# A change to a kernel

A Trainium2 kernel in raw Bass. Each change is traced through the code before it is run; then its result is given, and at the end why.

## The inputs

From the reference program:

~~~python
kernel_name = 'mk_cond_seq_d2_seqx_r4_9dc53d'
~~~

The reference program's inputs, by name, type and shape:

~~~text
x: float32 [2, 1024, 256]
cond_1024: float32 [2, 256]
pos_S: int32 [1024]
L0_cond_Wm: float32 [256, 1536]
L0_cond_bm: float32 [1536]
L0_cond_Lam_re: float32 [64]
L0_cond_Lam_im: float32 [64]
L0_cond_B_re: float32 [64, 256]
L0_cond_B_im: float32 [64, 256]
L0_cond_C_re: float32 [256, 64]
L0_cond_C_im: float32 [256, 64]
L0_cond_D_diag: float32 [256]
L0_cond_log_step: float32 [64]
L0_cond_Wc: float32 [256, 512]
L0_cond_bc: float32 [512]
L0_cond_W1: float32 [256, 1024]
L0_cond_b1: float32 [1024]
L0_cond_W2: float32 [1024, 256]
L0_cond_b2: float32 [256]
L1_cond_adaln_w: float32 [256, 1536]
L1_cond_adaln_b: float32 [1536]
L1_cond_qkv_w: float32 [256, 768]
L1_cond_lnq_w: float32 [16]
L1_cond_lnk_w: float32 [16]
L1_cond_proj_w: float32 [256, 256]
L1_cond_proj_b: float32 [256]
L1_cond_w1_w: float32 [256, 704]
L1_cond_w3_w: float32 [256, 704]
L1_cond_w2_w: float32 [704, 256]
~~~

## The kernel

This version passes the check below. Parts that the changes do not touch are left out, as marked.

~~~python
from contextlib import ExitStack
import numpy as np
import concourse.bass as bass
from concourse import mybir
F32 = mybir.dt.float32
BF16 = mybir.dt.bfloat16
I32 = mybir.dt.int32
ACT = mybir.ActivationFunctionType
ALU = mybir.AluOpType
AX = mybir.AxisListType
B, T, D = 2, 1024, 256
P = 128
CH = 512
HC = T // CH
NCH = B * HC
TT = CH // P
NT = T // P
KD = D // P
S = 64
F = 4 * D
FC = F // P
NH, DH = 16, 16
HM = 704
MC = (HM + P - 1) // P
HMP = MC * P
QP = 4
QD = 4
NQ = NH // QD
SP_ROWS = 6 * DH
ST_ROWS = SP_ROWS + 3
LN_EPS, RMS_EPS = 1e-5, 1e-6
MAGIC = 12582912.0
INV2PI = float(np.float32(1.0 / (2 * np.pi)))
TWO_PI_HI = 6.28125
TWO_PI_LO = float(np.float32(2 * np.pi - 6.28125))
LN2_HI = 0.693359375
LN2_LO = float(np.float32(np.log(2.0) - 0.693359375))
def build(nc, A):
    es = ExitStack()
    with es:
        def sb(name, shape, dt=F32):
            return es.enter_context(nc.sbuf_tensor(name, shape, dt))
        def sem(name):
            return es.enter_context(nc.semaphore(name))
        P01, P23, P45, P67 = [es.enter_context(nc.psum_tensor(n, [P, 2 * CH], F32)) for n in ("P01", "P23", "P45", "P67")]
        x_tok = sb("x_tok", [P, B * NT, D])
        xn = sb("xn", [P, TT, D])
# ... lines 48 to 62 left out
        scal = sb("scal", [P, 8, KD, B])
        SH_A, SC_A, SC_FF, SH_FF, SH_MSA, SC_MSA, SH_MLP, SC_MLP = range(8)
        tmp = [sb(f"tmp{q}", [P, 2, D]) for q in range(2)]
        qnm = sb("qnm", [P, 5, 2 * NH])
        bn6 = sb("bn6", [P, TT, 6])
        mv = sb("mv", [P, TT, 2])
        nrm = sb("nrm", [P, 5, TT])
        ropeA = sb("ropeA", [P, NT, 2, DH])
        ropeB = sb("ropeB", [P, NT, 2, DH])
        v_tok = sb("v_tok", [P, NT, D])
# ... lines 73 to 78 left out
        def carve(base, at, shape, dt=F32):
            n = int(np.prod(shape[1:])) * (2 if dt == BF16 else 4) // 4
            ap = base[0:shape[0], at:at + n]
            if dt != F32:
                ap = ap.bitcast(dt)
            if len(shape) == 3:
                ap = ap.rearrange("p (a b) -> p a b", a=shape[1])
            if len(shape) == 4:
                ap = ap.rearrange("p (a b c) -> p a b c", a=shape[1], b=shape[2])
            return ap, at + n
# ... lines 89 to 97 left out
        sq, at = carve(work, at, [P, 2, CH])
# ... lines 99 to 139 left out
        lnw, at = carve(sreg, at, [P, 2, DH])
# ... lines 141 to 167 left out
        ones_set = sem("ones_set")
        consts = sem("consts")
# ... lines 170 to 185 left out
        u_ready = sem("u_ready")
        u_used = sem("u_used")
        out_ready = sem("out_ready")
        out_used = sem("out_used")
        x_upd = sem("x_upd")
        nstep = sem("nstep")
        sstep = sem("sstep")
        bu_ready = sem("bu_ready")
        z_ready = sem("z_ready")
# ... lines 195 to 198 left out
        sq_ready = sem("sq_ready")
        qn_done = sem("qn_done")
        v_copied = sem("v_copied")
        rope_done = sem("rope_done")
        qnstep = sem("qnstep")
        qsstep = sem("qsstep")
        part_ready = sem("part_ready")
        split_act = sem("split_act")
# ... lines 207 to 224 left out
        SCAN_STEPS = 5
        START = {id(q): 2 for q in (tr_ready, u_used, out_ready, u_ready, stk_act, v_copied,
# ... lines 227 to 230 left out
        def start(eng, *sems):
            for q in sems:
                eng.sem_inc(q, START[id(q)])
        def reach(eng, q, n):
            eng.wait_ge(q, n + START.get(id(q), 0))
        class Steps:
            def __init__(self, eng, s, base=0):
                self.eng, self.s, self.base, self.n = eng, s, base, 0
            def __call__(self, ins):
                ins.then_inc(self.s, 1)
                self.n += 1
            def wait(self):
                reach(self.eng, self.s, self.base + self.n)
        PRE_COPIES = 2 + B * KD + 1 + 3
        LN_STEPS, RMS_STEPS = 21, 22
        QN_STEPS, QS_STEPS = 14, 2
        SHIFT_STEPS = 6
        MAXIMA = QD * NT * HC
        WITH_SHIFT, WITH_OUT = MAXIMA + 1, 2
        A_BATCH = WITH_SHIFT * NQ + WITH_OUT * NQ
        def shift_at(b, m):
            return A_BATCH * b + WITH_SHIFT * 2 + (WITH_SHIFT + WITH_OUT) * (m - 1)
        def before(b, n):
            return shift_at(b, n)
        def entries(u, with_out, with_max):
            todo = []
            if with_max:
                first = [0]
                for w in range(QD * NT):
                    first.append(min(MAXIMA, first[-1] + 2 + (w % 4 == 2)))
                todo = [("max", k) for k in range(first[u], first[u + 1])]
            if with_out and u in (8, 12):
                todo.insert(1, ("out", (u - 8) // 4))
            if with_max and u == 30:
                todo.append(("shift", 0))
            return todo
        def settle(eng):
            eng.sem_inc(passed, 1)
        def tok(c):
            return bass.ds(TT * c, TT)
# ... lines 271 to 273 left out
        def _(sp):
            d = sp.dma_start
            start(sp, shift_dma)
            for i, n in enumerate(("L0_cond_log_step", "L0_cond_Lam_re", "L0_cond_Lam_im")):
                for z in range(2):
                    d(prm[z * S:(z + 1) * S, (2, 0, 1)[i]:(2, 0, 1)[i] + 1], A[n].unsqueeze(1)).then_inc(ld_prm, 16)
            for k in range(KD):
                d(condT[:, k, :], A["cond_1024"][:, k * P:(k + 1) * P].rearrange("b p -> p b")).then_inc(ld_cond, 16)
            def load_x(c):
                d(x_tok[:, tok(c), :], A["x"].rearrange("(t p) d -> p t d", p=P)[:, tok(c), :]).then_inc(ld_x0 if c == 0 else ld_x, 16)
            d(bias22[:, 0:10], A["L0_cond_bm"][0:10 * P].rearrange("(m p) -> p m", p=P)).then_inc(ld_mod, 16)
            d(row_gate[:, 0, :], A["L0_cond_bm"][2 * D:3 * D].partition_broadcast(P)).then_inc(ld_mod, 16)
            d(w_mod, A["L0_cond_Wm"].rearrange("(k p) n -> p k n", p=P)).then_inc(ld_mod, 16)
            for z, (top, bot) in enumerate((("re", "im"), ("im", "re"))):
                d(b_nat[0:S, z, :], A[f"L0_cond_B_{top}"]).then_inc(ld_s5, 16)
                d(b_nat[S:P, z, :], A[f"L0_cond_B_{bot}"]).then_inc(ld_s5, 16)
                d(c_nat[:, z, :, 0:S], A[f"L0_cond_C_{top}"].rearrange("(k p) s -> p k s", p=P)).then_inc(ld_s5, 16)
                d(c_nat[:, z, :, S:P], A[f"L0_cond_C_{bot}"].rearrange("(k p) s -> p k s", p=P)).then_inc(ld_s5, 16)
            d(d_vec, A["L0_cond_D_diag"].rearrange("(k p) -> p k", p=P)).then_inc(ld_s5, 16)
            d(w_cond, A["L0_cond_Wc"].rearrange("(k p) n -> p k n", p=P)).then_inc(ld_adaln, 16)
            d(w_ada, A["L1_cond_adaln_w"].rearrange("(k p) n -> p k n", p=P)).then_inc(ld_adaln, 16)
            load_x(0)
            for i, (n, lo) in enumerate((("L0_cond_bm", 5), ("L1_cond_adaln_b", 2), ("L1_cond_adaln_b", 5))):
                d(row_gate[:, 1 + i, :], A[n][lo * D:(lo + 1) * D].partition_broadcast(P)).then_inc(ld_adaln, 16)
            for n, first, lo in (("L0_cond_bc", 0, 10), ("L1_cond_adaln_b", 0, 14), ("L1_cond_adaln_b", 6, 18)):
                d(bias22[:, lo:lo + 4], A[n][first * P:(first + 4) * P].rearrange("(m p) -> p m", p=P)).then_inc(ld_adaln, 16)
            for c in range(1, NCH):
                load_x(c)
            d(w_ff1[:, :, :], A["L0_cond_W1"].rearrange("(k p) n -> p k n", p=P)).then_inc(ld_ffn, 16)
            d(w_ff2[:, :, :], A["L0_cond_W2"].rearrange("(k p) n -> p k n", p=P)).then_inc(ld_ffn, 16)
            d(b_ff1[:, :], A["L0_cond_b1"].rearrange("(m p) -> p m", p=P)).then_inc(ld_ffn, 16)
            d(w_qkv[:, :, :], A["L1_cond_qkv_w"].rearrange("(k p) n -> p k n", p=P)).then_inc(ld_blk, 16)
            d(w_proj[:, :, :], A["L1_cond_proj_w"].rearrange("(k p) n -> p k n", p=P)).then_inc(ld_blk, 16)
            d(w_g1[:, :, 0:HM], A["L1_cond_w1_w"].rearrange("(k p) n -> p k n", p=P)).then_inc(ld_blk, 16)
            d(w_g3[:, :, 0:HM], A["L1_cond_w3_w"].rearrange("(k p) n -> p k n", p=P)).then_inc(ld_blk, 16)
            full = HM // P
            d(w_g2[:, 0:full, :], A["L1_cond_w2_w"][0:full * P].rearrange("(k p) n -> p k n", p=P)).then_inc(ld_blk, 16)
            d(w_g2[0:HM - full * P, full, :], A["L1_cond_w2_w"][full * P:HM]).then_inc(ld_blk, 16)
            sp.wait_ge(rows_split, 1)
            sp.wait_ge(consts, 13)
            for i in range(3):
                d(bias_rows[i:i + 1, :, :].rearrange("p a d -> p (a d)"), row_hml[:, i, :]).then_inc(ld_rows, 16)
            def send_shift(b, m, at):
                reach(sp, bank_used, at)
                for s in range(3):
                    dst = q_st[SP_ROWS + s:SP_ROWS + s + 1, bass.ds(QD * m, QD), :].rearrange("s h (t q) -> s (h t) q", q=P)
                    d(dst, shiftT[QD * NT * s:QD * NT * (s + 1), :]).then_inc(shift_dma, 16)
            with sp.Fori(0, B) as b:
                send_shift(b, 0, A_BATCH * b + WITH_SHIFT)
                with sp.Fori(0, NQ - 1) as n:
                    send_shift(b, n + 1, shift_at(b, n + 1))
                for h in range(HC):
                    c = HC * b + h
                    reach(sp, x_upd, 2 * (4 + 4 * b + 2 + h + 1))
                    d(A["out"].rearrange("(t p) d -> p t d", p=P)[:, tok(c), :], x_tok[:, tok(c), :]).then_inc(st_out, 16)
            sp.wait_ge(st_out, 16 * B * HC)
        @block.gpsimd
        def _(pool):
            d = pool.dma_start
            start(pool, rope_done)
            g = nc.gpsimd
            g.iota(scr1.bitcast(I32), pattern=[[1, T]], base=0, channel_multiplier=0).then_inc(consts, 1)
            pool.wait_ge(consts, 1)
            g.tensor_copy(iota, scr1.bitcast(I32)).then_inc(consts, 1)
            pool.wait_ge(consts, 2)
            g.memset(ident[:, :], 0.0).then_inc(consts, 1)
            pool.wait_ge(consts, 3)
            g.affine_select(out=ident[:, :], in_=ident[:, :], compare_op=ALU.not_equal, fill=1.0,
                            base=0, pattern=[[-1, P]], channel_multiplier=1).then_inc(consts, 1)
            pool.wait_ge(consts, 4)
            g.tensor_copy(ident_bf[:, :], ident[:, :]).then_inc(consts, 1)
            g.memset(ones_row[:, :], 1.0).then_inc(consts, 1)
            d(pos_i.bitcast(I32), A["pos_S"].rearrange("(t p) -> p t", p=P)).then_inc(ld_late, 16)
            d(lnw[:, 0, :], A["L1_cond_lnq_w"].partition_broadcast(P)).then_inc(ld_late, 16)
            d(lnw[:, 1, :], A["L1_cond_lnk_w"].partition_broadcast(P)).then_inc(ld_late, 16)
            d(row_in[:, 0, :], A["L0_cond_b2"].unsqueeze(0)).then_inc(ld_late, 16)
            d(row_in[:, 1, :], A["L1_cond_proj_b"].unsqueeze(0)).then_inc(ld_late, 16)
            g.memset(w_g1[:, :, HM:HMP], 0.0).then_inc(consts, 1)
            g.memset(w_g3[:, :, HM:HMP], 0.0).then_inc(consts, 1)
            pool.wait_ge(consts, 8)
            g.memset(w_g2[HM - (MC - 1) * P:P, MC - 1, :], 0.0).then_inc(consts, 1)
            pool.wait_ge(consts, 9)
            g.memset(bias_rows[:, :, :], 0.0).then_inc(consts, 1)
            g.memset(ones_bf[:, :], 1.0).then_inc(consts, 1)
            g.memset(v_quad[:, :, :, :], 0.0).then_inc(consts, 1)
            pool.wait_ge(consts, 12)
            g.memset(v_quad[:, :, :, DH:DH + 1], 1.0).then_inc(consts, 1)
            pre = Steps(pool, pool_pre)
            def ts(out, in0, s1, s2, op0, op1=None):
                pre(g.tensor_scalar(out, in0, s1, s2, op0) if op1 is None else g.tensor_scalar(out, in0, s1, s2, op0, op1))
                pre.wait()
            def tt(out, a, b, op):
                pre(g.tensor_tensor(out=out, in0=a, in1=b, op=op))
                pre.wait()
            def cp(out, a):
                pre(g.tensor_copy(out, a))
                pre.wait()
            M, AD, SU = ALU.mult, ALU.add, ALU.subtract
            pool.wait_ge(ld_late, 16 * 5)
            for i in range(8):
                f = float(np.float32(1.0) / np.float32(10000.0 ** (i / 8)))
# ... lines 375 to 379 left out
            def reduce_angle(out, a, s):
                ts(s, a, INV2PI, MAGIC, M, AD)
                ts(s, s, MAGIC, None, SU)
                ts(ang[:, 4, :], s, -TWO_PI_HI, None, M)
                tt(out, ang[:, 4, :], a, AD)
                ts(ang[:, 4, :], s, -TWO_PI_LO, None, M)
                tt(out, ang[:, 4, :], out, AD)
# ... lines 387 to 393 left out
            tt(flat(row_r), flat(row_in), row_hml[:, 0], SU)
            cp(row_hml[:, 1], flat(row_r))
            g.tensor_tensor(out=row_hml[:, 2], in0=flat(row_r), in1=row_hml[:, 1], op=SU).then_inc(rows_split, 1)
            pool.wait_ge(act_trig, 6)
            sn = a3(3)
            cs = a3(4)
            e = DH // 2
            ts(lnw[:, 0, :], lnw[:, 0, :], 1.0 / float(np.sqrt(DH)), None, M)
            for z in range(2):
                w = lambda lo: lnw[:, z, lo:lo + e].unsqueeze(1).to_broadcast([P, NT, e])
                pre(g.tensor_tensor(out=ropeA[:, :, z, 0:e], in0=cs, in1=w(0), op=M))
# ... lines 405 to 409 left out
            def rotate(b, t):
                i = NT * b + t
                z = t % 2
                reach(pool, qn_done, i + 1)
                reach(pool, rope_done, 4 * i)
                if t >= 2:
                    pool.wait_ge(part_ready, 3 * (i - 1))
                src = qn[:, z, :].rearrange("p (a h d) -> p a h d", a=2, h=NH)
                dst_a = ra[:, z, :].rearrange("p (a h d) -> p a h d", a=2, h=NH)
                dst_b = rb.rearrange("p (a h d) -> p a h d", a=2, h=NH)
                ca = ropeA[:, t, :, :].unsqueeze(2).to_broadcast([P, 2, NH, DH])
                g.tensor_tensor(out=dst_a, in0=src, in1=ca, op=ALU.mult).then_inc(rope_done, 1)
                e = DH // 2
                for lo, hi in ((0, e), (e, 0)):
                    cb = ropeB[:, t, :, lo:lo + e].unsqueeze(2).to_broadcast([P, 2, NH, e])
                    g.tensor_tensor(out=dst_b[:, :, :, lo:lo + e], in0=src[:, :, :, hi:hi + e], in1=cb,
                                    op=ALU.mult).then_inc(rope_done, 1)
                reach(pool, rope_done, 4 * i + 3)
                g.tensor_tensor(out=ra[:, z, :], in0=ra[:, z, :], in1=rb, op=ALU.add).then_inc(rope_done, 1)
            def stage_v(b, n):
                reach(pool, v_copied, NT * (b + 1))
                reach(pool, pv_step, QP * NT * (4 * b + n))
                g.tensor_copy(v_quad[:, :, :, 0:DH],
                              v_tok[:, :, bass.ds(QD * DH * n, QD * DH)].rearrange("p t (h d) -> p t h d", h=QD))\
                 .then_inc(vq_ready, 1)
            pool.wait_ge(rope_w, 1)
            pool.wait_ge(pre_copied, PRE_COPIES)
            for i in range(1, 4):
                g.tensor_tensor(out=gate[:, i], in0=gate[:, i], in1=row_gate[:, i, :].unsqueeze(1).to_broadcast([P, B, D]), op=AD)\
                 .then_inc(gates_done, 1)
            pool.wait_ge(gates_done, 3)
            reach(pool, out_used, 2 * B * HC)
            one_pair = float(np.array([0x3F803F80], np.uint32).view(np.float32)[0])
            g.memset(k_st[SP_ROWS:P, :, :].bitcast(F32), one_pair).then_inc(ones_set, 1)
            with pool.Fori(0, B) as b:
                for t in range(NT):
                    rotate(b, t)
                with pool.Fori(0, NQ) as n:
                    stage_v(b, n)
        @block.vector
        def _(dve):
            v = nc.vector
            start(dve, out_used, x_upd, sstep, qn_done, stk_dve, bank_used)
            pre = Steps(dve, dve_pre)
            def ts(out, in0, s1, s2, op0, op1=None):
                if op1 is None:
                    pre(v.tensor_scalar(out, in0, s1, None, op0))
                else:
                    pre(v.tensor_scalar(out, in0, s1, s2, op0, op1))
                pre.wait()
            def tt(out, a, b, op):
                pre(v.tensor_tensor(out=out, in0=a, in1=b, op=op))
                pre.wait()
            def stt(out, a, s, b, op0, op1):
                pre(v.scalar_tensor_tensor(out=out, in0=a, scalar=s, in1=b, op0=op0, op1=op1))
                pre.wait()
            def cp(out, a):
                pre(v.tensor_copy(out, a))
                pre.wait()
            M, AD, SU = ALU.mult, ALU.add, ALU.subtract
            def rsqrt(st, r, a, n):
                vv, y, hv, t0, t1 = (r[:, q, 0:n] for q in range(5))
                st(v.tensor_scalar(hv, vv, -0.5, None, M))
                st(v.tensor_scalar(t0.bitcast(I32), vv.bitcast(I32), 1, None, ALU.logical_shift_right))
                st.wait()
                st(v.tensor_scalar(y.bitcast(I32), t0.bitcast(I32), -1.0, 1597463007.0, M, AD))
                st.wait()
                for q in range(3):
                    st(v.tensor_tensor(out=t0, in0=y, in1=y, op=M))
                    st.wait()
                    st(v.tensor_tensor(out=t1, in0=t0, in1=hv, op=M))
                    st.wait()
                    st(v.scalar_tensor_tensor(out=y, in0=t1, scalar=1.5, in1=y, op0=AD, op1=M))
                    st.wait()
            def norm(c, g, gx, rms):
                st = Steps(dve, nstep, 8 * LN_STEPS + RMS_STEPS * (gx - 8) if rms else LN_STEPS * gx)
                for j in range(TT):
                    st(v.bn_stats(bn6[:, j, :], x_tok[:, bass.ds(TT * c + j, 1), :].rearrange("p a d -> p (a d)")))
                st.wait()
                settle(dve)
                for j in range(TT):
                    st(v.bn_aggr(mv[:, j, :], bn6[:, j, :]))
                st.wait()
                if rms:
                    st(v.tensor_tensor(out=nrm[:, 1, :], in0=mv[:, :, 0], in1=mv[:, :, 0], op=M))
                    st.wait()
                    st(v.scalar_tensor_tensor(out=nrm[:, 0, :], in0=nrm[:, 1, :], scalar=RMS_EPS, in1=mv[:, :, 1], op0=AD, op1=AD))
                else:
                    st(v.tensor_scalar(nrm[:, 0, :], mv[:, :, 1], LN_EPS, None, AD))
                st.wait()
                rsqrt(st, nrm, None, TT)
                reach(dve, tr_ready, g)
                for j in range(TT):
                    src = x_tok[:, bass.ds(TT * c + j, 1), :].rearrange("p a d -> p (a d)")
                    if rms:
                        ins = v.tensor_scalar(xn[:, j, :], src, nrm[:, 1, j:j + 1], None, M)
                    else:
                        ins = v.tensor_scalar(xn[:, j, :], src, mv[:, j, 0:1], nrm[:, 1, j:j + 1], SU, M)
                    ins.then_inc(xn_ready, 1)
                assert st.n == (RMS_STEPS if rms else LN_STEPS), st.n
            def residual(c, b, o, gi, xo):
                for q in range(2):
                    reach(dve, out_ready, 2 * o + q + 1)
                    reach(dve, x_upd, 2 * xo + q)
                    po = P45[:, q * CH:(q + 1) * CH].rearrange("p (a d) -> p a d", a=2)
                    gt = gate[:, gi, bass.ds(b, 1), :].to_broadcast([P, 2, D])
                    xx = x_tok[:, bass.ds(TT * c + 2 * q, 2), :]
                    v.tensor_tensor(out=tmp[q][:, :, :], in0=po, in1=gt, op=M).then_inc(out_used, 1)
                    reach(dve, out_used, 2 * o + q + 1)
                    v.tensor_tensor(out=xx, in0=xx, in1=tmp[q][:, :, :], op=AD).then_inc(x_upd, 1)
# ... lines 520 to 568 left out
            tt(col(PHL), col(PHI), col(PHH), SU)
            dve.wait_ge(consts, 2)
            ts(scr0, iota, col(PHH), None, M)
            ts(scr1, scr0, MAGIC, MAGIC, AD, SU)
# ... lines 573 to 581 left out
            ts(col(X2), col(X1), MAGIC, MAGIC, AD, SU)
            v.tensor_tensor(out=col(TC), in0=col(X1), in1=col(X2), op=SU).then_inc(trig_ready, 1)
            dve.wait_ge(ld_x0, 16)
            norm(0, 0, 0, False)
            m2 = lambda i: mods[:, i:i + 2, :]
            def take_mods(lo, hi, at, col0):
                dve.wait_ge(mods_mm, at)
                v.tensor_tensor(out=mods[:, lo:hi, :], in0=P01[:, col0 + B * lo:col0 + B * hi].rearrange("p (m b) -> p m b", b=B),
                                in1=bias22[:, lo:hi].unsqueeze(2).to_broadcast([P, hi - lo, B]), op=AD).then_inc(mods_used, 1)
                dve.wait_ge(mods_used, at)
            take_mods(0, 6, 1, 0)
            pre(v.tensor_copy(scal[:, SH_A], m2(0)))
            pre(v.tensor_scalar(scal[:, SC_A], m2(2), 1.0, None, AD))
            dve.wait_ge(ld_s5, 16 * 9)
            v.tensor_tensor(out=d_gate, in0=m2(4), in1=d_vec.unsqueeze(2).to_broadcast([P, KD, B]), op=M).then_inc(dgate_ready, 1)
            dve.wait_ge(act_trig, 4)
            tt(col(LR), col(MAG), col(TC), M)
# ... lines 599 to 615 left out
            ts(col(S2), col(CI), -2.0, None, M)
            tt(col(S3), col(S2), col(SGN), M)
            ts(col(S4), col(CR), -2.0, None, M)
            dve.wait_ge(gate_a_mm, 1)
            dve.wait_ge(ld_mod, 16 * 3)
            tt(gate[:, 0], P45[:, 0:CH].rearrange("p (b d) -> p b d", b=B), row_gate[:, 0, :].unsqueeze(1).to_broadcast([P, B, D]), AD)
            dve.wait_ge(pre_copied, 2)
# ... lines 623 to 640 left out
            def s5_residual(c):
                for q in range(2):
                    reach(dve, out_ready, 2 * c + q + 1)
                    xx = x_tok[:, bass.ds(TT * c + 2 * q, 2), :].rearrange("p a d -> p (a d)")
                    v.tensor_tensor(out=xx, in0=xx, in1=P45[:, q * CH:(q + 1) * CH], op=AD).then_inc(out_used, 1)
            dve.wait_ge(ld_x, 16 * (NCH - 1))
            norm(1, 1, 1, False)
            s5_scan(0, 0)
# ... lines 649 to 665 left out
                norm(c + 1, NCH + c + 1, NCH + c + 1, False)
                residual(c, c // HC, NCH + c, 1, c)
            residual(NCH - 1, B - 1, 2 * NCH - 1, 1, NCH - 1)
            def qk_norm(b, t):
                i = NT * b + t
                z = t % 2
                st = Steps(dve, qnstep, QN_STEPS * i)
                dve.wait_ge(sq_ready, i + 1)
                st(v.tensor_reduce(out=qnm[:, 3, :], in_=sq[:, z, :].rearrange("p (h d) -> p h d", d=DH), axis=AX.X, op=AD))
                st.wait()
                st(v.tensor_scalar(qnm[:, 0, :], qnm[:, 3, :], 1.0 / DH, RMS_EPS, M, AD))
                st.wait()
                rsqrt(st, qnm, None, 2 * NH)
                bank = P23[:, z * CH:(z + 1) * CH].rearrange("p (h d) -> p h d", d=DH)
                rr = qnm[:, 1, :].unsqueeze(2).to_broadcast([P, 2 * NH, DH])
                if t >= 2:
                    reach(dve, rope_done, 4 * (i - 1))
                v.tensor_tensor(out=qn[:, z, :].rearrange("p (h d) -> p h d", d=DH), in0=bank, in1=rr, op=M).then_inc(qn_done, 1)
                assert st.n == QN_STEPS, st.n
            def qk_split(b, t):
                i = NT * b + t
                st = Steps(dve, qsstep, QS_STEPS * i)
                z = t % 2
                if t >= 2:
                    dve.wait_ge(split_act, 4 * (i - 1))
                reach(dve, rope_done, 4 * i + 4)
                v.tensor_copy(hb[:, z, :], ra[:, z, :]).then_inc(part_ready, 1)
                dve.wait_ge(part_ready, 3 * i + 1)
                st(v.tensor_tensor(out=r1, in0=ra[:, z, :], in1=hb[:, z, :], op=SU))
                st.wait()
                v.tensor_copy(mb[:, z, :], r1).then_inc(part_ready, 1)
                dve.wait_ge(part_ready, 3 * i + 2)
                if t >= 2:
                    dve.wait_ge(stkT_dve, 2 * (i - 1))
                sp = split[:, z, :].rearrange("p (a h r) -> p a h r", a=2, h=NH)
                r4 = r1.rearrange("p (a h d) -> p a h d", a=2, h=NH)
                m4 = mb[:, z, :].rearrange("p (a h d) -> p a h d", a=2, h=NH)
                st(v.tensor_tensor(out=sp[:, 0, :, 5 * DH:6 * DH], in0=r4[:, 0], in1=m4[:, 0], op=SU))
                v.tensor_tensor(out=sp[:, 1, :, 2 * DH:3 * DH], in0=r4[:, 1], in1=m4[:, 1], op=SU).then_inc(part_ready, 1)
            def stack_in(b, t):
                i = NT * b + t
                for a in range(2):
                    dve.wait_ge(stkT_dve, 2 * i + a + 1)
                    dst = stacks[0:SP_ROWS, a, 8:16, t * P:(t + 1) * P]
                    src = P67[0:SP_ROWS, CH:2 * CH].bitcast(BF16).rearrange("p (h q) -> p h q", h=8)
                    v.tensor_copy(dst, src).then_inc(stk_dve, 1)
            def take_max(k, seq, pos):
                hd, t, half = k // 16, k // 2 % 8, k % 2
                dve.wait_ge(bank_ready, seq + 1)
                v.tensor_reduce(out=pmax[:, hd, t, half:half + 1], in_=P67[:, (pos % 2) * CH:(pos % 2 + 1) * CH], axis=AX.X,
                                op=ALU.max).then_inc(bank_used, 1)
# ... lines 717 to 732 left out
            def shift_copy(b, m, seq, pos):
                dve.wait_ge(bank_ready, seq + 1)
                reach(dve, shift_dma, 48 * (4 * b + m))
                v.tensor_copy(shiftT[:, :], P67[0:3 * QD * NT, (pos % 2) * CH:(pos % 2) * CH + P // 2].bitcast(BF16))\
                 .then_inc(bank_used, 1)
            def attn_out(b, m, half, seq, pos):
                dve.wait_ge(bank_ready, seq + 1)
                pt = P67[:, (pos % 2) * CH:(pos % 2 + 1) * CH].rearrange("p (t h d) -> p t h d", t=TT, h=QD)
                tl = slice(TT * half, TT * (half + 1))
                v.reciprocal(rden[:, tl, :].unsqueeze(3), pt[:, :, :, DH:DH + 1]).then_inc(astep, 1)
                dve.wait_ge(astep, 2 * (4 * b + m) + half + 1)
                dst = attn[:, tl, bass.ds(QD * DH * m, QD * DH)].rearrange("p t (h d) -> p t h d", h=QD)
                v.tensor_tensor(out=dst, in0=pt[:, :, :, 0:DH], in1=rden[:, tl, :].unsqueeze(3).to_broadcast([P, TT, QD, DH]),
                                op=M).then_inc(bank_used, 1)
# ... lines 747 to 759 left out
            def to_block(b, h):
                reach(dve, x_upd, 2 * (4 + 4 * b))
                settle(dve)
                norm(HC * b + h, 8 + 6 * b + h, 8 + 4 * b + h, True)
            with dve.Fori(0, B) as b:
                for h in range(HC):
                    if h == 0:
                        to_block(b, 0)
                    for t in range(TT * h, TT * (h + 1)):
                        qk_norm(b, t)
                        if t >= 3:
                            stack_in(b, t - 3)
                        if t >= 1:
                            qk_split(b, t - 1)
                        if t == TT - 2:
                            to_block(b, 1)
# ... lines 776 to 803 left out
        def _(act):
# ... lines 805 to 808 left out
            act.wait_ge(act_silu, 1)
            a.activation(cond_b, condT.unsqueeze(3).to_broadcast([P, KD, B, P]), ACT.Copy).then_inc(cond_ready, 1)
            a.activation(silu_b, csilu.unsqueeze(3).to_broadcast([P, KD, B, P]), ACT.Copy).then_inc(cond_ready, 1)
            act.wait_ge(ld_s5, 16 * 9)
            a.activation(b_nat[S:P, 1, :], b_nat[S:P, 1, :], ACT.Copy, scale=-1.0).then_inc(bneg, 1)
# ... lines 814 to 823 left out
            for b in range(B):
                for k in range(KD):
                    a.activation(d_diag[:, b, k, :], ident[:, :], ACT.Copy, scale=d_gate[:, k, b:b + 1]).then_inc(pre_copied, 1)
            a.activation(decay, prm[:, 9:10].to_broadcast([P, CH]), ACT.Copy).then_inc(pre_copied, 1)
            def evacuate(g, par, b, sc, sh):
                reach(act, tr_ready, g + 1)
                reach(act, u_used, g - 1)
                settle(act)
                for k in range(KD):
                    src = P01[:, k * CH:(k + 1) * CH]
                    if sc is None:
                        ins = a.activation(uT[par][:, k, :], src, ACT.Copy)
                    else:
                        ins = a.activation(uT[par][:, k, :], src, ACT.Identity,
                                           scale=scal[:, sc, k, bass.ds(b, 1)], bias=scal[:, sh, k, bass.ds(b, 1)])
                    ins.then_inc(u_ready, 1)
            act.wait_ge(s5_w, 1)
            evacuate(0, 0, 0, SC_A, SH_A)
            act.wait_ge(gates_mm, 1)
            for i in range(1, 4):
                bank = (P45, P67)[i // 2][:, i % 2 * CH:(i % 2 + 1) * CH]
                a.activation(gate[:, i], bank.rearrange("p (b d) -> p b d", b=B), ACT.Copy).then_inc(pre_copied, 1)
            with act.Fori(0, B - 1) as b:
                for h in range(1, HC + 1):
# ... lines 848 to 855 left out
            def gelus(c):
                for m in range(FC):
                    act.wait_ge(h_ready, FC * c + m + 1)
                    bank = (P23, P67)[m // 2 % 2][:, (m % 2) * CH:(m % 2 + 1) * CH]
                    a.activation(hT[:, m, :], bank, ACT.Gelu_apprx_tanh, bias=b_ff1[:, m:m + 1]).then_inc(gelu_done, 1)
            gelus(0)
            with act.Fori(0, B - 1) as b:
# ... lines 863 to 869 left out
            def tile_in(b, t):
                i = NT * b + t
                z = t % 2
                act.wait_ge(qk_ready, i + 1)
                a.activation(sq[:, z, :], P23[:, z * CH:(z + 1) * CH], ACT.Square).then_inc(sq_ready, 1)
                act.wait_ge(v_ready, i + 1)
                a.activation(v_tok[:, t, :], P45[:, z * CH:z * CH + D], ACT.Copy).then_inc(v_copied, 1)
# ... lines 877 to 889 left out
            def stack_in(b, t):
                i = NT * b + t
                for w in range(2):
                    act.wait_ge(stkT_act, 2 * i + w + 1)
                    dst = stacks[0:SP_ROWS, w, 0:8, t * P:(t + 1) * P]
                    src = P67[0:SP_ROWS, 0:CH].bitcast(BF16).rearrange("p (h q) -> p h q", h=8)
                    a.activation(dst, src, ACT.Copy).then_inc(stk_act, 1)
            def exps(b, n, with_out):
                for u in range(QD * NT):
                    t, hd = u // QD, u % QD
                    act.wait_ge(st_ready, QD * NT * (4 * b + n) + u + 1)
                    if hd == 0:
                        reach(act, pv_step, QP * (NT * (4 * b + n) + t - 1))
                    a.activation(probs[:, t % 2, hd, :], (P01, P23)[u % 2][:, :], ACT.Exp).then_inc(p_ready, 1)
                    if with_out and u in (2, 4):
                        pv_copy(b, n - 1, (u - 2) // 2, before(b, n))
            def pv_copy(b, m, half, seq):
                reach(act, pv_step, QP * NT * (4 * b + m) + QP * (NT - 1) + QP // 2 * (half + 1))
                act.wait_ge(bank_ready, seq)
                a.activation(pv_sb[:, half * CH:(half + 1) * CH], P45[:, half * CH:(half + 1) * CH], ACT.Copy).then_inc(pv_copied, 1)
# ... lines 910 to 943 left out
        def _(pe):
            mm = nc.tensor.matmul
            start(pe, tr_ready, u_used, out_ready, pv_step)
            def transposes(g, gx, src):
                reach(pe, u_ready, 2 * g)
                for j in range(TT):
                    if gx is not None:
                        pe.wait_ge(xn_ready, TT * gx + j + 1)
                    for k in range(KD):
                        ins = nc.tensor.transpose(P01[:, k * CH + j * P:k * CH + (j + 1) * P], src(j)[:, k * P:(k + 1) * P], ident[:, :])
                ins.then_inc(tr_ready, 1)
# ... lines 955 to 965 left out
            def vectors(chunks, first, at):
                for i, (w, r, m) in enumerate(chunks):
                    for k in range(KD):
                        ins = mm(P01[:, at + B * (first + i):at + B * (first + i + 1)], w[:, k, m * P:(m + 1) * P], r[:, k, :],
                                 start=(k == 0), stop=(k == KD - 1))
                ins.then_inc(mods_mm, 1)
            def gate_rows(i, w, r, lo):
                for b in range(B):
                    dst = (P45, P67)[i // 2][:, ((i % 2) * B + b) * D:((i % 2) * B + b + 1) * D]
                    for k in range(KD):
                        ins = mm(dst, r[:, k, b, :], w[:, k, lo * D:(lo + 1) * D], start=(k == 0), stop=(k == KD - 1))
                return ins
# ... lines 978 to 987 left out
            def s5_in(c, h):
                reach(pe, u_ready, 2 * c + 2)
                reach(pe, sstep, SCAN_STEPS * (c - 1))
                for z in range(2):
                    for k in range(KD):
                        ins = mm((P23, P67)[h][:, z * CH:(z + 1) * CH], b_T[:, z, k, :], uT[h][:, k, :], start=(k == 0), stop=(k == KD - 1))
                ins.then_inc(bu_ready, 1)
# ... lines 995 to 1076 left out
            def stack_T(b, t, tells):
# ... lines 1078 to 1080 left out
                sp = split[:, t % 2, :].rearrange("p (a h r) -> p a h r", a=2, h=NH)
                for w in range(2):
                    for e, (freed, ready) in enumerate(((stk_act, stkT_act), (stk_dve, stkT_dve))):
                        reach(pe, freed, 2 * i + w)
                        bank = P67[0:SP_ROWS, e * CH:(e + 1) * CH].bitcast(BF16)
                        for hd in range(8):
                            ins = nc.tensor.transpose(bank[:, hd * P:(hd + 1) * P], sp[:, w, 8 * e + hd, :], ident_bf[:, :])
                            if tells and w == 0 and e == 0 and hd == 0:
                                ins.then_inc(u_used, 1)
                        ins.then_inc(ready, 1)
            def max_item(m, k, pos):
                hd, t, half = k // 16, k // 2 % 8, k % 2
                head = bass.ds(QD * m + hd, 1)
                mm(P67[:, (pos % 2) * CH:(pos % 2 + 1) * CH],
                   q_st[0:SP_ROWS, head, t * P:(t + 1) * P].rearrange("p a q -> p (a q)"),
                   k_st[0:SP_ROWS, head, half * CH:(half + 1) * CH].rearrange("p a q -> p (a q)"),
                   start=True, stop=True).then_inc(bank_ready, 1)
            def bank_free(base, pos):
                reach(pe, bank_used, base + pos - 1 if pos else base)
            def shift_T(b, m, pos):
                pe.wait_ge(mstep, SHIFT_STEPS * (4 * b + m + 1))
                nc.tensor.transpose(P67[0:3 * QD * NT, (pos % 2) * CH:(pos % 2) * CH + P // 2].bitcast(BF16), shift3[:, :],
                                    ident_bf[:, :]).then_inc(bank_ready, 1)
            def out_T(b, m, half, pos):
                reach(pe, pv_copied, 2 * (4 * b + m) + half + 1)
                for j in range(TT):
                    ins = nc.tensor.transpose(P67[:, (pos % 2) * CH + j * P:(pos % 2) * CH + (j + 1) * P],
                                              pv_sb[:, half * CH + j * P:half * CH + (j + 1) * P], ident[:, :])
                ins.then_inc(bank_ready, 1)
# ... lines 1110 to 1208 left out
INS = ("x", "cond_1024", "pos_S", "L0_cond_Wm", "L0_cond_bm", "L0_cond_Lam_re", "L0_cond_Lam_im", "L0_cond_B_re",
# ... lines 1210 to 1212 left out
def kernel(**inputs):
# ... lines 1214 to 1217 left out
    for name in INS:
# ... lines 1219 to 1222 left out
        aps[name] = nc.dram_tensor(f"in_{name}", a.shape, mybir.dt.from_np(a.dtype), kind="ExternalInput").ap()
    aps["out"] = nc.dram_tensor("out", (B * T, D), F32, kind="ExternalOutput").ap()
# ... lines 1225 to 1228 left out
~~~

## The check

Each version is built for the chip and then run in the instruction-level simulator with its race detector on. The run must end, and the outputs must be finite and agree with the reference within bounds. A version can fail by a data race, a semaphore race, a deadlock, NaN or inf, wrong values, a read of memory that it has not written, or a refusal by the build. The simulator fills memory that was never written with NaN and refuses most reads of bytes that still belong to an earlier tile.

## Change 1, to the kernel above

~~~diff
--- before.py
+++ after.py
@@ -63,10 +63,10 @@
         scal = sb("scal", [P, 8, KD, B])
         SH_A, SC_A, SC_FF, SH_FF, SH_MSA, SC_MSA, SH_MLP, SC_MLP = range(8)
         tmp = [sb(f"tmp{q}", [P, 2, D]) for q in range(2)]
-        qnm = sb("qnm", [P, 5, 2 * NH])
+        qnm = sb("qnm", [P, 2, 2 * NH])
         bn6 = sb("bn6", [P, TT, 6])
         mv = sb("mv", [P, TT, 2])
-        nrm = sb("nrm", [P, 5, TT])
+        nrm = sb("nrm", [P, 3, TT])
         ropeA = sb("ropeA", [P, NT, 2, DH])
         ropeB = sb("ropeB", [P, NT, 2, DH])
         v_tok = sb("v_tok", [P, NT, D])
@@ -188,6 +188,9 @@
         out_ready = sem("out_ready")
         out_used = sem("out_used")
         x_upd = sem("x_upd")
+        rstd_ready = sem("rstd_ready")
+        qsum_ready = sem("qsum_ready")
+        qrstd_ready = sem("qrstd_ready")
         nstep = sem("nstep")
         sstep = sem("sstep")
         bu_ready = sem("bu_ready")
@@ -200,7 +203,6 @@
         qn_done = sem("qn_done")
         v_copied = sem("v_copied")
         rope_done = sem("rope_done")
-        qnstep = sem("qnstep")
         qsstep = sem("qsstep")
         part_ready = sem("part_ready")
         split_act = sem("split_act")
@@ -242,8 +244,8 @@
             def wait(self):
                 reach(self.eng, self.s, self.base + self.n)
         PRE_COPIES = 2 + B * KD + 1 + 3
-        LN_STEPS, RMS_STEPS = 21, 22
-        QN_STEPS, QS_STEPS = 14, 2
+        LN_STEPS, RMS_STEPS = 2 * TT, 2 * TT + 2
+        QS_STEPS = 2
         SHIFT_STEPS = 6
         MAXIMA = QD * NT * HC
         WITH_SHIFT, WITH_OUT = MAXIMA + 1, 2
@@ -359,6 +361,13 @@
             pool.wait_ge(consts, 12)
             g.memset(v_quad[:, :, :, DH:DH + 1], 1.0).then_inc(consts, 1)
             pre = Steps(pool, pool_pre)
+            def rstd(gx, rms):
+                pool.wait_ge(nstep, 8 * LN_STEPS + RMS_STEPS * (gx - 7) if rms else LN_STEPS * (gx + 1))
+                var, eps = (nrm[:, 0, :], RMS_EPS) if rms else (mv[:, :, 1], LN_EPS)
+                g.tensor_scalar(nrm[:, 2, :], var, eps, -0.5, ALU.add, ALU.pow).then_inc(rstd_ready, 1)
+            def qk_rstd(b, t):
+                pool.wait_ge(qsum_ready, NT * b + t + 1)
+                g.tensor_scalar(qnm[:, 1, :], qnm[:, 0, :], DH * RMS_EPS, -0.5, ALU.add, ALU.pow).then_inc(qrstd_ready, 1)
             def ts(out, in0, s1, s2, op0, op1=None):
                 pre(g.tensor_scalar(out, in0, s1, s2, op0) if op1 is None else g.tensor_scalar(out, in0, s1, s2, op0, op1))
                 pre.wait()
@@ -394,11 +403,13 @@
             tt(flat(row_r), flat(row_in), row_hml[:, 0], SU)
             cp(row_hml[:, 1], flat(row_r))
             g.tensor_tensor(out=row_hml[:, 2], in0=flat(row_r), in1=row_hml[:, 1], op=SU).then_inc(rows_split, 1)
+            with pool.Fori(0, NCH + 1) as gx:
+                rstd(gx, False)
             pool.wait_ge(act_trig, 6)
             sn = a3(3)
             cs = a3(4)
             e = DH // 2
-            ts(lnw[:, 0, :], lnw[:, 0, :], 1.0 / float(np.sqrt(DH)), None, M)
+            ts(lnw[:, 1, :], lnw[:, 1, :], float(np.sqrt(DH)), None, M)
             for z in range(2):
                 w = lambda lo: lnw[:, z, lo:lo + e].unsqueeze(1).to_broadcast([P, NT, e])
                 pre(g.tensor_tensor(out=ropeA[:, :, z, 0:e], in0=cs, in1=w(0), op=M))
@@ -441,11 +452,19 @@
             reach(pool, out_used, 2 * B * HC)
             one_pair = float(np.array([0x3F803F80], np.uint32).view(np.float32)[0])
             g.memset(k_st[SP_ROWS:P, :, :].bitcast(F32), one_pair).then_inc(ones_set, 1)
+            with pool.Fori(NCH + 1, 2 * NCH) as gx:
+                rstd(gx, False)
             with pool.Fori(0, B) as b:
+                rstd(8 + 4 * b, True)
                 for t in range(NT):
+                    qk_rstd(b, t)
                     rotate(b, t)
+                    if t == TT - 2:
+                        rstd(8 + 4 * b + 1, True)
                 with pool.Fori(0, NQ) as n:
                     stage_v(b, n)
+                for h in range(HC):
+                    rstd(8 + 4 * b + 2 + h, True)
         @block.vector
         def _(dve):
             v = nc.vector
@@ -467,21 +486,7 @@
                 pre(v.tensor_copy(out, a))
                 pre.wait()
             M, AD, SU = ALU.mult, ALU.add, ALU.subtract
-            def rsqrt(st, r, a, n):
-                vv, y, hv, t0, t1 = (r[:, q, 0:n] for q in range(5))
-                st(v.tensor_scalar(hv, vv, -0.5, None, M))
-                st(v.tensor_scalar(t0.bitcast(I32), vv.bitcast(I32), 1, None, ALU.logical_shift_right))
-                st.wait()
-                st(v.tensor_scalar(y.bitcast(I32), t0.bitcast(I32), -1.0, 1597463007.0, M, AD))
-                st.wait()
-                for q in range(3):
-                    st(v.tensor_tensor(out=t0, in0=y, in1=y, op=M))
-                    st.wait()
-                    st(v.tensor_tensor(out=t1, in0=t0, in1=hv, op=M))
-                    st.wait()
-                    st(v.scalar_tensor_tensor(out=y, in0=t1, scalar=1.5, in1=y, op0=AD, op1=M))
-                    st.wait()
-            def norm(c, g, gx, rms):
+            def norm_stats(c, gx, rms):
                 st = Steps(dve, nstep, 8 * LN_STEPS + RMS_STEPS * (gx - 8) if rms else LN_STEPS * gx)
                 for j in range(TT):
                     st(v.bn_stats(bn6[:, j, :], x_tok[:, bass.ds(TT * c + j, 1), :].rearrange("p a d -> p (a d)")))
@@ -489,24 +494,25 @@
                 settle(dve)
                 for j in range(TT):
                     st(v.bn_aggr(mv[:, j, :], bn6[:, j, :]))
-                st.wait()
                 if rms:
+                    st.wait()
                     st(v.tensor_tensor(out=nrm[:, 1, :], in0=mv[:, :, 0], in1=mv[:, :, 0], op=M))
                     st.wait()
-                    st(v.scalar_tensor_tensor(out=nrm[:, 0, :], in0=nrm[:, 1, :], scalar=RMS_EPS, in1=mv[:, :, 1], op0=AD, op1=AD))
-                else:
-                    st(v.tensor_scalar(nrm[:, 0, :], mv[:, :, 1], LN_EPS, None, AD))
-                st.wait()
-                rsqrt(st, nrm, None, TT)
+                    st(v.tensor_tensor(out=nrm[:, 0, :], in0=nrm[:, 1, :], in1=mv[:, :, 1], op=AD))
+                assert st.n == (RMS_STEPS if rms else LN_STEPS), st.n
+            def norm_apply(c, g, gx, rms):
+                dve.wait_ge(rstd_ready, gx + 1)
                 reach(dve, tr_ready, g)
                 for j in range(TT):
                     src = x_tok[:, bass.ds(TT * c + j, 1), :].rearrange("p a d -> p (a d)")
                     if rms:
-                        ins = v.tensor_scalar(xn[:, j, :], src, nrm[:, 1, j:j + 1], None, M)
+                        ins = v.tensor_scalar(xn[:, j, :], src, nrm[:, 2, j:j + 1], None, M)
                     else:
-                        ins = v.tensor_scalar(xn[:, j, :], src, mv[:, j, 0:1], nrm[:, 1, j:j + 1], SU, M)
+                        ins = v.tensor_scalar(xn[:, j, :], src, mv[:, j, 0:1], nrm[:, 2, j:j + 1], SU, M)
                     ins.then_inc(xn_ready, 1)
-                assert st.n == (RMS_STEPS if rms else LN_STEPS), st.n
+            def norm(c, g, gx, rms):
+                norm_stats(c, gx, rms)
+                norm_apply(c, g, gx, rms)
             def residual(c, b, o, gi, xo):
                 for q in range(2):
                     reach(dve, out_ready, 2 * o + q + 1)
@@ -582,7 +588,7 @@
             ts(col(X2), col(X1), MAGIC, MAGIC, AD, SU)
             v.tensor_tensor(out=col(TC), in0=col(X1), in1=col(X2), op=SU).then_inc(trig_ready, 1)
             dve.wait_ge(ld_x0, 16)
-            norm(0, 0, 0, False)
+            norm_stats(0, 0, False)
             m2 = lambda i: mods[:, i:i + 2, :]
             def take_mods(lo, hi, at, col0):
                 dve.wait_ge(mods_mm, at)
@@ -616,6 +622,7 @@
             ts(col(S2), col(CI), -2.0, None, M)
             tt(col(S3), col(S2), col(SGN), M)
             ts(col(S4), col(CR), -2.0, None, M)
+            norm_apply(0, 0, 0, False)
             dve.wait_ge(gate_a_mm, 1)
             dve.wait_ge(ld_mod, 16 * 3)
             tt(gate[:, 0], P45[:, 0:CH].rearrange("p (b d) -> p b d", b=B), row_gate[:, 0, :].unsqueeze(1).to_broadcast([P, B, D]), AD)
@@ -666,22 +673,20 @@
                 norm(c + 1, NCH + c + 1, NCH + c + 1, False)
                 residual(c, c // HC, NCH + c, 1, c)
             residual(NCH - 1, B - 1, 2 * NCH - 1, 1, NCH - 1)
-            def qk_norm(b, t):
+            def qk_sums(b, t):
+                z = t % 2
+                dve.wait_ge(sq_ready, NT * b + t + 1)
+                v.tensor_reduce(out=qnm[:, 0, :], in_=sq[:, z, :].rearrange("p (h d) -> p h d", d=DH), axis=AX.X, op=AD)\
+                 .then_inc(qsum_ready, 1)
+            def qk_scale(b, t):
                 i = NT * b + t
                 z = t % 2
-                st = Steps(dve, qnstep, QN_STEPS * i)
-                dve.wait_ge(sq_ready, i + 1)
-                st(v.tensor_reduce(out=qnm[:, 3, :], in_=sq[:, z, :].rearrange("p (h d) -> p h d", d=DH), axis=AX.X, op=AD))
-                st.wait()
-                st(v.tensor_scalar(qnm[:, 0, :], qnm[:, 3, :], 1.0 / DH, RMS_EPS, M, AD))
-                st.wait()
-                rsqrt(st, qnm, None, 2 * NH)
+                dve.wait_ge(qrstd_ready, i + 1)
                 bank = P23[:, z * CH:(z + 1) * CH].rearrange("p (h d) -> p h d", d=DH)
                 rr = qnm[:, 1, :].unsqueeze(2).to_broadcast([P, 2 * NH, DH])
                 if t >= 2:
                     reach(dve, rope_done, 4 * (i - 1))
                 v.tensor_tensor(out=qn[:, z, :].rearrange("p (h d) -> p h d", d=DH), in0=bank, in1=rr, op=M).then_inc(qn_done, 1)
-                assert st.n == QN_STEPS, st.n
             def qk_split(b, t):
                 i = NT * b + t
                 st = Steps(dve, qsstep, QS_STEPS * i)
@@ -707,7 +712,7 @@
                 for a in range(2):
                     dve.wait_ge(stkT_dve, 2 * i + a + 1)
                     dst = stacks[0:SP_ROWS, a, 8:16, t * P:(t + 1) * P]
-                    src = P67[0:SP_ROWS, CH:2 * CH].bitcast(BF16).rearrange("p (h q) -> p h q", h=8)
+                    src = (P67, P01)[a][0:SP_ROWS, CH:2 * CH].bitcast(BF16).rearrange("p (h q) -> p h q", h=8)
                     v.tensor_copy(dst, src).then_inc(stk_dve, 1)
             def take_max(k, seq, pos):
                 hd, t, half = k // 16, k // 2 % 8, k % 2
@@ -766,9 +771,10 @@
                     if h == 0:
                         to_block(b, 0)
                     for t in range(TT * h, TT * (h + 1)):
-                        qk_norm(b, t)
+                        qk_sums(b, t)
                         if t >= 3:
                             stack_in(b, t - 3)
+                        qk_scale(b, t)
                         if t >= 1:
                             qk_split(b, t - 1)
                         if t == TT - 2:
@@ -892,7 +898,7 @@
                 for w in range(2):
                     act.wait_ge(stkT_act, 2 * i + w + 1)
                     dst = stacks[0:SP_ROWS, w, 0:8, t * P:(t + 1) * P]
-                    src = P67[0:SP_ROWS, 0:CH].bitcast(BF16).rearrange("p (h q) -> p h q", h=8)
+                    src = (P67, P01)[w][0:SP_ROWS, 0:CH].bitcast(BF16).rearrange("p (h q) -> p h q", h=8)
                     a.activation(dst, src, ACT.Copy).then_inc(stk_act, 1)
             def exps(b, n, with_out):
                 for u in range(QD * NT):
@@ -1081,8 +1087,10 @@
                 sp = split[:, t % 2, :].rearrange("p (a h r) -> p a h r", a=2, h=NH)
                 for w in range(2):
                     for e, (freed, ready) in enumerate(((stk_act, stkT_act), (stk_dve, stkT_dve))):
-                        reach(pe, freed, 2 * i + w)
-                        bank = P67[0:SP_ROWS, e * CH:(e + 1) * CH].bitcast(BF16)
+                        reach(pe, freed, 2 * (i - 1) + w + 1)
+                        if w == 1:
+                            reach(pe, u_ready, 2 * (8 + 6 * b) + (2 if t < TT else 4) if not tells else 2 * (8 + 6 * b) + 4)
+                        bank = (P67, P01)[w][0:SP_ROWS, e * CH:(e + 1) * CH].bitcast(BF16)
                         for hd in range(8):
                             ins = nc.tensor.transpose(bank[:, hd * P:(hd + 1) * P], sp[:, w, 8 * e + hd, :], ident_bf[:, :])
                             if tells and w == 0 and e == 0 and hd == 0:
~~~

### Trace

1. Hunks in order.
- `qnm` goes from 5 to 2 rows and `nrm` from 5 to 3.
- `rstd_ready`, `qsum_ready` and `qrstd_ready` are added; `qnstep` is removed.
- `LN_STEPS = 2 * TT` = 8, `RMS_STEPS` = 10; `QN_STEPS` is dropped.
- GpSimd gains `rstd` and `qk_rstd`. Calls: gx 0..4 before the rope tables, gx 5..7 after `ones_set`, and four per b in the block loop. The scale on `lnw` moves from row 0 to row 1.
- VectorE loses `rsqrt`; `norm` becomes `norm_stats` plus `norm_apply`, split apart for chunk 0.
- `qk_norm` becomes `qk_sums` and `qk_scale`, with `stack_in` between them.
- `stack_in` on both engines and `stack_T` use P67 for w=0 and P01 for w=1, with a new `freed` count and a `u_ready` wait.

2. Arithmetic. LayerNorm: (var + 1e-5)^-0.5, where `mv[:, :, 1]` is the variance. RMS: `nrm[:, 0]` = mean² + var, then (that + eps)^-0.5. For q and k, (sum + 16·eps)^-0.5 equals (mean + eps)^-0.5 / 4. The 1/4 on q replaces the old `1.0 / float(np.sqrt(DH))` on `lnw[:, 0]`. On k it is cancelled by `ts(lnw[:, 1, :], lnw[:, 1, :], float(np.sqrt(DH)), None, M)`. The values agree.

3. Step counts. LN: 4 `bn_stats` + 4 `bn_aggr` = 8. RMS: 8 + 2 = 10. The asserts hold. GpSimd waits: gx=0 for 8, gx=4 for 40, gx=7 for 64; gx=8 for 64+10=74, gx=15 for 64+80=144. VectorE's bases are 8·gx and 64+10(gx-8), so each wait is met exactly when that norm's statistics end. `rstd_ready` is counted in gx order: 0..4, 5..7, then 8+4b, 9+4b, 10+4b, 11+4b, matching `dve.wait_ge(rstd_ready, gx + 1)`.

4. Are all statistics complete at the count? The last LN steps are four `bn_aggr` with no wait after them; the fourth increment carries the count. The Trainium skill's PSUM page says VectorE's queue is strict FIFO and that engine-attached increments fire at completion. `nstep` comes from VectorE alone, so 8 means all four ended.

5. Can GpSimd overwrite `nrm[:, 2]` while `norm_apply(gx)` still reads it? GpSimd's next write waits for the next norm's `bn_aggr`. Those are queued on VectorE behind the apply instructions and behind `st.wait()` on the later `bn_stats`, so the reads have ended. In the other direction, `mv` is rewritten by VectorE only after it passed `rstd_ready` gx+1, so GpSimd's read of `mv` is over.

6. `qnm`. Row 0: `qk_sums(t+1)` follows `qk_scale(t)`, which waited `qrstd_ready` i+1, so GpSimd has read it. Row 1: GpSimd writes tile i+1 after `rotate(b, t)`, whose `reach(pool, qn_done, i + 1)` proves `qk_scale` finished its read. Both rows are written before any read. The old rows 2..4 have no remaining printed user.

7. GpSimd legality. The new operands are `nrm`, `mv` and `qnm`, all SBUF; no PSUM operand reaches GpSimd. The bank in P23 is still read by VectorE in `qk_scale`. Whether GpSimd accepts `ALU.pow` the Trainium skill does not say, and no printed line rejects it.

8. Does GpSimd's new early loop cause a cycle? It sits after `rows_split`, so SP's row loads are unaffected. Rope and gate work now waits for gx=4. Before gx=5, GpSimd needs `out_used` 2·4=8, which the four `s5_residual` calls supply with two increments each. GpSimd does not need gx=5 for that. VectorE's `norm(c + 1, NCH + c + 1, ...)` starts at gx=5 and can wait for GpSimd. Lines 649 to 665, which hold the gx=4 call and any gate wait near it, are left out; the loop bound `NCH + 1` fits the printed dependence.

9. Chunk 0. `norm_apply(0, 0, 0, False)` moves past `take_mods` and the coefficient steps. GpSimd's gx=0 comes before its `act_trig` wait. Nothing printed between the two halves writes `mv` or `nrm`. PE's order of mods and first transposes is left out, but `take_mods` must read P01 before `transposes(0)` overwrites it, so a late apply suits it.

10. Block loop, b=0. VectorE: stats gx 8, apply, sums0, scale0, sums1, scale1, split0, sums2, scale2, split1, stats gx 9, apply, sums3, stack_in0, scale3. GpSimd: rstd 8, q0, rotate0, q1, rotate1, q2, rotate2, rstd 9, q3. `rotate(2)` waits `part_ready` 3, met by split0. Split1 waits `rope_done` 8, met by rotate1. gx 9 needs only split1 before it. No cycle. Last trip t=7: `rotate(7)` waits `part_ready` 18, from split5, issued in iteration 6. After `stage_v`, gx 10 and 11 follow.

11. `stack_in(t-3)` now sits ahead of `qk_scale(t)`. It needs transposes of tile t-3, fed by split(t-3) two iterations earlier. A stall would need PE to put work depending on `qn_done` for tile t ahead of that stack; a P23 half holds tile t and is next wanted by tile t+2, so none is evident.

12. `freed` counts. For i=0, w=0: 2·(-1)+1 = -1, plus START 2 gives 1, already met. For i=3, w=0: 5, meaning copies (0,0) to (2,0), so P67's last contents were taken. For i=3, w=1: 6, which includes (2,1), so P01's were taken. Each engine's copy reads the same tile as PE writes: `(P67, P01)[w]` on ScalarE, `(P67, P01)[a]` on VectorE. The halves remain separate banks.

13. P01 against block transposes. `evacuate(8+6b)` raises `u_ready` to 2·(8+6b)+2, and the second half's to +4. The `tells` call and all t≥4 wait for +4, so a stack there follows evacuation; later stacks inherit that in PE order. Is a stack with t<4 placed before the second `transposes` overwritten uncopied? `transposes` waits only for `u_ready` and `xn_ready`. VectorE's order puts `stack_in` for tile 0 after the apply of gx 9. So the safe layout is the second transposes preceding tile 0's stack. That order lies in the left-out lines, as does ScalarE's placement of `evacuate` against its `stack_in`. A lag of three tiles, as VectorE shows, makes tile 0 the first stack after qkv of tile 3, which fits `tells` and +4. No printed line shows the bad order.

14. After the loop over t, scores reuse P01 and P67 while reading q_st and k_st, which are made of the copied stacks, so their readiness entails the copies.

15. Forecast: the arithmetic, counts and GpSimd–VectorE handshakes close. The riskiest new access is the w=1 stack in P01, closed as far as printed by the `u_ready` wait and by `freed` at 2i. A PSUM race there is the main alternative, a deadlock next. A pass is expected.

Verdict before the run: it passes the check (chance of passing: 64 in 100).

### Result

The version was refused by the build.

~~~text
AssertionError: tensor_scalar on nc.gpsimd: op0=add and op1=pow must each be one of bypass, add, subtract, mult, max, min, is_equal, is_gt, is_ge, is_le, is_lt, the Pool engine's TENSOR_SCALAR op set (neuron-cc: NCC_IXCG966 "Instruction engine check failed (Pool)"; a bit-vector op pair is a Vector-engine-only form there, NCC_IBIR766). not_equal and the bit-vector ops run on nc.vector.tensor_scalar; divide, pow, mod and abs_max on neither engine's tensor_scalar
  line 1233, in kernel: build(nc, aps)
  line 332, in build: @block.gpsimd
  line 407, in _: rstd(gx, False)
  line 367, in rstd: g.tensor_scalar(nrm[:, 2, :], var, eps, -0.5, ALU.add, ALU.pow).then_inc(rstd_ready, 1)
~~~

## Trying a fix

The build refuses the `g.tensor_scalar` in `rstd` (line 367), reached from `rstd(gx, False)` (line 407): `op0=add` is in the Pool engine's set, `op1=pow` is not. The change set this off by replacing VectorE's `rsqrt` with one `ALU.pow`. `qk_rstd` carries the same pair and would be refused next; trace step 7 left this point open. VectorE's `tensor_scalar` has no `pow` either, and the old seed's `logical_shift_right` is Vector-only. This repair forms the reciprocal root on GpSimd from allowed operations, with a wait between dependent steps and scratch rows for them. Halving the converted bit pattern by `mult` replaces the shift; three Newton steps need only `mult` and `add`. Keeping it on GpSimd preserves the change's aim and handshakes.

~~~diff
--- before.py
+++ after.py
@@ -64,8 +64,8 @@
         SH_A, SC_A, SC_FF, SH_FF, SH_MSA, SC_MSA, SH_MLP, SC_MLP = range(8)
         tmp = [sb(f"tmp{q}", [P, 2, D]) for q in range(2)]
-        qnm = sb("qnm", [P, 2, 2 * NH])
+        qnm = sb("qnm", [P, 4, 2 * NH])
         bn6 = sb("bn6", [P, TT, 6])
         mv = sb("mv", [P, TT, 2])
-        nrm = sb("nrm", [P, 3, TT])
+        nrm = sb("nrm", [P, 5, TT])
         ropeA = sb("ropeA", [P, NT, 2, DH])
         ropeB = sb("ropeB", [P, NT, 2, DH])
@@ -192,4 +192,6 @@
         qsum_ready = sem("qsum_ready")
         qrstd_ready = sem("qrstd_ready")
+        pool_rstep = sem("pool_rstep")
+        pool_qstep = sem("pool_qstep")
         nstep = sem("nstep")
         sstep = sem("sstep")
@@ -362,11 +364,31 @@
             g.memset(v_quad[:, :, :, DH:DH + 1], 1.0).then_inc(consts, 1)
             pre = Steps(pool, pool_pre)
+            ROOT_STEPS = 15
+            def inv_root(st, y, vv, t, var, eps, done):
+                def step(ins):
+                    st(ins)
+                    st.wait()
+                step(g.tensor_scalar(vv, var, eps, None, ALU.add))
+                step(g.tensor_copy(t, vv.bitcast(I32)))
+                step(g.tensor_scalar(t, t, -0.5, 1597463007.0, ALU.mult, ALU.add))
+                step(g.tensor_copy(y.bitcast(I32), t))
+                for q in range(3):
+                    step(g.tensor_tensor(out=t, in0=y, in1=y, op=ALU.mult))
+                    step(g.tensor_tensor(out=t, in0=t, in1=vv, op=ALU.mult))
+                    step(g.tensor_scalar(t, t, -0.5, 1.5, ALU.mult, ALU.add))
+                    ins = g.tensor_tensor(out=y, in0=y, in1=t, op=ALU.mult)
+                    if q < 2:
+                        step(ins)
+                    else:
+                        ins.then_inc(done, 1)
+                assert st.n == ROOT_STEPS, st.n
             def rstd(gx, rms):
                 pool.wait_ge(nstep, 8 * LN_STEPS + RMS_STEPS * (gx - 7) if rms else LN_STEPS * (gx + 1))
                 var, eps = (nrm[:, 0, :], RMS_EPS) if rms else (mv[:, :, 1], LN_EPS)
-                g.tensor_scalar(nrm[:, 2, :], var, eps, -0.5, ALU.add, ALU.pow).then_inc(rstd_ready, 1)
+                inv_root(Steps(pool, pool_rstep, ROOT_STEPS * gx), nrm[:, 2, :], nrm[:, 3, :], nrm[:, 4, :], var, eps, rstd_ready)
             def qk_rstd(b, t):
                 pool.wait_ge(qsum_ready, NT * b + t + 1)
-                g.tensor_scalar(qnm[:, 1, :], qnm[:, 0, :], DH * RMS_EPS, -0.5, ALU.add, ALU.pow).then_inc(qrstd_ready, 1)
+                inv_root(Steps(pool, pool_qstep, ROOT_STEPS * (NT * b + t)), qnm[:, 1, :], qnm[:, 2, :], qnm[:, 3, :], qnm[:, 0, :],
+                         DH * RMS_EPS, qrstd_ready)
             def ts(out, in0, s1, s2, op0, op1=None):
                 pre(g.tensor_scalar(out, in0, s1, s2, op0) if op1 is None else g.tensor_scalar(out, in0, s1, s2, op0, op1))
~~~

No `pow` remains. Each root counts 4 + 11 = 15 waited steps, and its last multiply raises the old ready semaphore, so the handshakes stay. `qnm` at 4 rows and `nrm` at 5 do not exceed their original sizes. Scratch is reused only after VectorE has passed the previous ready count. The fp32-to-int32 copy on GpSimd is new. The larger risk is a fault the refusal hid: the P01 stacks or the early GpSimd loop, whose partners lie partly in left-out lines. Chance of passing: 66 in 100.

The patched version failed with a data race.

~~~text
RaceCondition: Serialization hazard (Pool instruction with Q7 core 0 writing SBUF partitions 96-111 then Pool instruction with Q7 core 6 writing SBUF partitions 96-111): the earlier instruction is Pool instruction #146 and engine Pool is only synchronized with Pool instructions through #145 when the current instruction issues; two Q7 cores both reading, or both writing, the same 16 SBUF partitions at the same time can corrupt data and hang the Pool engine (seen on trn2 hardware). Make the Pool engine wait for the earlier instruction's completion before it issues the current one.
Earlier instruction:
I-377 :  PL Memset wait:S[out_used]>=10 out=[dt.float32@stacks_set+1581056:[[16384, 32], [1, 8192]]] mode=Const constant=1065369472  update:S[ones_set]++1
Current instruction:
[cut]
~~~

### A second try, on top of the first

The first fault is gone: the build accepts the root steps, and a second fault that the refusal hid now shows. Pool instruction #146, I-377, is the memset of `k_st[SP_ROWS:P, :, :]`; its wait `out_used>=10` is 2·4 plus the start value 2. It begins at partition 96, so core 0 writes partitions 96 to 111. The current instruction is cut in the message, but its core 6 on those partitions fits a full-height operand starting at 0. The change put `rstd(gx, False)` directly after this memset. Its `nstep` wait does not cover `ones_set`, so Pool is synchronized only through #145. Pool has to wait for `ones_set` first. No other printed GpSimd write off partition 0 lacks one: `w_g2` is followed by `consts` 9.

~~~diff
--- before.py
+++ after.py
@@ -475,4 +475,5 @@
             one_pair = float(np.array([0x3F803F80], np.uint32).view(np.float32)[0])
             g.memset(k_st[SP_ROWS:P, :, :].bitcast(F32), one_pair).then_inc(ones_set, 1)
+            pool.wait_ge(ones_set, 1)
             with pool.Fori(NCH + 1, 2 * NCH) as gx:
                 rstd(gx, False)
~~~

The memset alone raises `ones_set`, so waiting for 1 proves its completion before the first full-height root step can issue. The wait depends on nothing later in any queue, hence adds no cycle and changes no count. Root steps already wait for one another. What remains is a later hidden fault in the block loop: the alternating P67 and P01 stacks and their `freed` counts, which no run has yet been shown to clear. Chance of passing: 72 in 100.

The patched version passed the check.

The passing run confirms both causes: without `pow` the build goes through, and with the `ones_set` wait the check finds no race. The patch cures the fault and keeps the roots on GpSimd. It gives up the single-instruction root and the overlap of the `k_st` memset with the GpSimd instructions behind it. The run does not test the 15 root steps' waits one by one, and the patched version was not run on a chip.

## Why change 1 failed

The deciding rule is the op set of the Pool engine's `tensor_scalar`, which the message states: both ops of a pair have to belong to it. Before the change the root was formed on VectorE by `rsqrt`, from a shift and Newton rounds, and the printed `tensor_scalar` calls on GpSimd used only mult, add and subtract.

The refusal hid a second fault, and its rule is another one. In a Pool compute instruction the Q7 cores are counted from the operand's start partition, so two instructions that start at different partitions can put two cores on the same 16. The Trainium skill's GPSIMD Engine Reference says that consecutive Pool instructions are not a barrier between the cores; for these two instructions the message asks for a wait on the earlier one's completion. Before the change, `rotate` came next after the memset, behind its `qn_done` wait. That wait likely covered the memset through lines left out.

On a chip. The build refuses this version, so no program exists and nothing reaches a chip.

The trace in hindsight. Step 7 went wrong. It left the legality of `ALU.pow` open with "no printed line rejects it", and step 15 then forecast a pass, so an unsettled point counted as legal. The `rsqrt` that the change removed was a hint that pow was unavailable in `tensor_scalar`, not proof.

Step 1 noted the calls for gx=5 to 7 after `ones_set`, and step 8 asked about them only whether there is a cycle. Neither asked whether the memset on `k_st[SP_ROWS:P, :, :]` was complete before the next GpSimd write. That was the second fault.

Step 13 left open whether a stack with t below `TT` comes before the second transposes; the `u_ready` wait of such a stack, other than the `tells` call, asks for only `+ 2`. The patched version keeps that wait, and the check passed with it, so no PSUM race was found there. Step 15's main alternative, a PSUM race, did not occur; the race that came was between two GpSimd writes to SBUF.

The step counts in step 3 recount correctly, and the `qnm` row ordering in step 6 holds.

To carry over. When a change moves arithmetic to GpSimd through `tensor_scalar`, check every op of the pair against that engine's own op set; an op that nothing printed shows in use there is an open risk, not a closed step.
